# A change to a kernel

A Trainium2 kernel in Tile for eight cores. Each change is traced through the code before it is run; then its result is given, and at the end why.

## The inputs

From the reference program:

~~~python
kernel_name = 'mk_seq_postln_d2_jaxref_r8_9a316b'
~~~

The reference program's inputs, by name, type and shape, before any split over the cores:

~~~text
L0_attn_x: bfloat16 [16, 256, 128]
L0_attn_q_w: bfloat16 [16, 64, 128]
L0_attn_q_b: bfloat16 [16, 1, 64]
L0_attn_k_w: bfloat16 [16, 64, 128]
L0_attn_k_b: bfloat16 [16, 1, 64]
L0_attn_v_w: bfloat16 [16, 64, 128]
L0_attn_v_b: bfloat16 [16, 1, 64]
L0_attn_l_w: bfloat16 [128, 1024]
L0_attn_l_b: bfloat16 [1, 128]
L0_ffn_gate_w: bfloat16 [64, 128]
L0_ffn_gate_bias: bfloat16 [64]
L0_ffn_Wg: bfloat16 [64, 88, 128]
L0_ffn_Wu: bfloat16 [64, 88, 128]
L0_ffn_Wd: bfloat16 [64, 128, 88]
L0_ffn_Sg: bfloat16 [176, 128]
L0_ffn_Su: bfloat16 [176, 128]
L0_ffn_Sd: bfloat16 [128, 176]
L1_attn_wq: bfloat16 [128, 128]
L1_attn_bq: bfloat16 [128]
L1_attn_wk: bfloat16 [128, 128]
L1_attn_bk: bfloat16 [128]
L1_attn_wv: bfloat16 [128, 128]
L1_attn_bv: bfloat16 [128]
L1_attn_wo: bfloat16 [128, 128]
L1_attn_bo: bfloat16 [128]
L1_attn_rot_cos: bfloat16 [512, 4]
L1_attn_rot_sin: bfloat16 [512, 4]
L1_ffn_CB: bfloat16 [128, 128]
L1_ffn_SCB: bfloat16 [128]
L1_ffn_bias: bfloat16 [128]
~~~

## The kernel

This version passes the check below.

~~~python
import contextlib
import numpy as np
import ml_dtypes
import concourse.bass as bass
from concourse import mybir
BF = mybir.dt.bfloat16
F32 = mybir.dt.float32
AF = mybir.ActivationFunctionType
OP = mybir.AluOpType
AX = mybir.AxisListType
def input_shard_spec():
    return {"L0_attn_x": (("core_a", "core_b", "hbm"), None, None)}
def _consts():
    ident = np.eye(128, dtype=np.float32)
    sel = np.zeros((128, 4, 128), np.float32)
    for eg in range(4):
        for p in range(128):
            sel[eg * 16 + p // 8, eg, p] = 1.0
    p = np.arange(128)
    kmask = np.zeros((128, 64), np.float32)
    kmask[:] = (((p % 32) // 8)[:, None] == (np.arange(64) // 16)[None, :])
    vmask = np.zeros((128, 32), np.float32)
    vmask[:] = (((p % 64) // 16)[:, None] == (np.arange(32) // 8)[None, :])
    rep8 = (np.arange(128)[None, :] % 8 == p[:, None]).astype(np.float32)
    hsel = ((p % 32)[:, None] == ((p % 64) // 16)[None, :]).astype(np.float32)
    cen = np.eye(128, dtype=np.float32) - 1.0 / 128.0
    return np.concatenate([ident, sel.reshape(128, 512), kmask, vmask, rep8, cen, hsel], axis=1)
def kernel(tc, ins, outs):
    nc = tc.nc
    out = outs[0]
    PE, DVE, ACT, POOL, SP = nc.tensor, nc.vector, nc.scalar, nc.gpsimd, nc.sync
    cst_d = nc.inline_tensor(_consts().astype(ml_dtypes.bfloat16), name="cst_bf")
    id32_d = nc.inline_tensor(np.eye(128, dtype=np.float32), name="cst_id32")
    with (
        tc.sbuf_pool(name="w", bufs=1) as W,
        tc.sbuf_pool(name="work", bufs=2) as S,
        tc.psum_pool(name="ps", bufs=4) as PS,
        tc.psum_pool(name="pm", bufs=2) as PM,
        tc.psum_pool(name="pacc", bufs=2) as PA,
        contextlib.ExitStack() as stack,
        tc.manual_schedule(),
    ):
        def wt(shape, name, d=BF):
            return W.tile(shape, d, name=name)
        def mm(name="mm", d=F32):
            return PM.tile([128, 2048 // (4 if d == F32 else 2)], d, name=name, tag="mm")
        def sb(name="s"):
            return PS.tile([128, 512], F32, name=name, tag="s")
        x_d = ins["L0_attn_x"]
        xT = wt([128, 512], "xT")
        wkT = wt([128, 1024], "wkT")
        wqT = wt([128, 1024], "wqT")
        wvT = wt([128, 1024], "wvT")
        kb = wt([128, 8], "kb")
        vb = wt([128, 1024], "vb")
        cst = wt([128, 128 + 512 + 64 + 32 + 128 + 128 + 128], "cst")
        ident = cst[:, 0:128]
        sel = cst[:, 128:640].rearrange("p (g q) -> p g q", g=4)
        kmask = cst[:, 640:704]
        vmask = cst[:, 704:736]
        rep8 = cst[:, 736:864]
        cen = cst[:, 864:992]
        hsel = cst[:, 992:1120]
        id32 = wt([128, 128], "id32", F32)
        xtok = wt([128, 4, 128], "xtok")
        def hpd(k):
            return ins[k][:, :, :].rearrange("h p d -> (h p) d")
        def bload(eng, key, n, name, pool=None):
            t = (pool or wt)([128, n], name)
            eng.dma_start(out=t[:], in_=ins[key][:, :].flatten().partition_broadcast(128)
                          if len(ins[key].shape) == 2 else ins[key][:].partition_broadcast(128))
            return t
        wdn = [wt([128, 16, 88], f"wdn{g}") for g in range(4)]
        lwT = wt([128, 8, 128], "lwT")
        gwT = wt([128, 64], "gwT")
        sgT = wt([128, 176], "sgT")
        suT = wt([128, 176], "suT")
        wgT = [wt([128, 128, 11], f"wgT{g}") for g in range(4)]
        wuT = [wt([128, 128, 11], f"wuT{g}") for g in range(4)]
        sdn = wt([128, 176], "sdn")
        def load_wdn(g):
            SP.dma_start(out=wdn[g][:], in_=ins["L0_ffn_Wd"][g * 16:(g + 1) * 16].rearrange("e h i -> h e i"))
        idb = wt([128, 128], "idb")
        idle = wt([128, 512], "idle")
        DVE.memset(idle[:], 0.0)
        def keep_clock(t, n):
            for _ in range(n):
                PE.matmul(t[:], idle[:, 0:128], idle[:], start=True, stop=True)
        ACT.dma_start(
            out=xtok[:].rearrange("p (b i) d -> p b (i d)", b=2),
            in_=x_d[:, :, :].rearrange("b (p i) d -> p b (i d)", i=2))
        ACT.dma_start(out=idb[:], in_=cst_d[:, 0:128])
        POOL.dma_start(out=kb[:], in_=ins["L0_attn_k_b"][:, :, :].flatten().rearrange("(a q) -> q a", q=128))
        mhalf = wt([128, 2], "mhalf", F32)
        POOL.memset(mhalf[:], -0.5)
        SP.dma_start_transpose(wkT[:], hpd("L0_attn_k_w"))
        SP.dma_start_transpose(wqT[:], hpd("L0_attn_q_w"))
        SP.dma_start_transpose(wvT[:], hpd("L0_attn_v_w"))
        SP.dma_start(out=vb[:], in_=ins["L0_attn_v_b"][:, :, :].flatten().partition_broadcast(128))
        lb = bload(POOL, "L0_attn_l_b", 128, "lb")
        POOL.dma_start(out=id32[:], in_=id32_d[:, :])
        gb = bload(POOL, "L0_ffn_gate_bias", 64, "gb")
        SP.dma_start(out=cst[:], in_=cst_d[:, :])
        load_wdn(0)
        SP.dma_start_transpose(lwT[:], ins["L0_attn_l_w"][:, :])
        SP.dma_start_transpose(gwT[:], ins["L0_ffn_gate_w"][:, :])
        SP.dma_start_transpose(sgT[:], ins["L0_ffn_Sg"][:, :])
        SP.dma_start_transpose(suT[:], ins["L0_ffn_Su"][:, :])
        SP.dma_start(out=sdn[:], in_=ins["L0_ffn_Sd"][:, :])
        for g in range(4):
            SP.dma_start_transpose(wgT[g][:].rearrange("d p a -> d (p a)"),
                                   ins["L0_ffn_Wg"][g * 16:(g + 1) * 16].rearrange("e i d -> (e i) d"))
            SP.dma_start_transpose(wuT[g][:].rearrange("d p a -> d (p a)"),
                                   ins["L0_ffn_Wu"][g * 16:(g + 1) * 16].rearrange("e i d -> (e i) d"))
            if g < 3:
                load_wdn(g + 1)
        sq = {}
        for k in ("wk", "wq", "wv", "wo"):
            sq[k] = wt([128, 128], k + "T1")
            SP.dma_start_transpose(sq[k][:], ins["L1_attn_" + k][:, :])
        cbT0 = wt([128, 128], "cbT0")
        SP.dma_start_transpose(cbT0[:], ins["L1_ffn_CB"][:, :])
        keep_clock(sb("clk"), 9)
        for b in range(2):
            xp = mm("xp", BF)
            for i in range(2):
                PE.transpose(xp[:, i * 128:(i + 1) * 128], xtok[:, 2 * b + i, :], idb[:])
            DVE.tensor_copy(xT[:, b * 256:(b + 1) * 256].rearrange("d (p i) -> d i p", i=2),
                            xp[:, :256].rearrange("d (i p) -> d i p", i=2))
        keep_clock(sb("clk"), 2)
        gbh = wt([128, 64], "gbh", F32)
        POOL.tensor_scalar(gbh[:], gb[:], 0.5, None, op0=OP.add)
        xr = wt([128, 4, 128], "xr", F32)
        POOL.tensor_tensor(xr[:], xtok[:], lb[:].unsqueeze(1).to_broadcast([128, 4, 128]), op=OP.add)
        wdT = [wt([128, 11, 128], f"wdT{g}") for g in range(4)]
        sdT = wt([128, 2, 128], "sdT")
        def prep_wd(k):
            tp = mm("wdp", BF)
            if k == 6:
                for s in range(2):
                    PE.transpose(tp[:88, s * 128:(s + 1) * 128], sdn[:, s * 88:(s + 1) * 88], ident)
                DVE.tensor_copy(sdT[:88].rearrange("p s h -> p (s h)"), tp[:88, :256])
                return
            idx = list(range(k * 8, min(k * 8 + 8, 44)))
            for n, t in enumerate(idx):
                g, a = divmod(t, 11)
                PE.transpose(tp[:, n * 128:(n + 1) * 128],
                             wdn[g][:].rearrange("h e i -> h (e i)")[:, a:1408:11], ident)
            n0 = 0
            while n0 < len(idx):
                g, a = divmod(idx[n0], 11)
                n1 = n0
                while n1 < len(idx) and idx[n1] // 11 == g:
                    n1 += 1
                DVE.tensor_copy(wdT[g][:, a:a + n1 - n0, :],
                                tp[:, n0 * 128:n1 * 128].rearrange("p (a h) -> p a h", h=128))
                n0 = n1
        P1 = {}
        def load_l1():
            P1["scb"] = bload(SP, "L1_ffn_SCB", 128, "scb")
            P1["fb"] = bload(SP, "L1_ffn_bias", 128, "fb")
            P1["bocol"] = wt([128, 1], "bocol")
            SP.dma_start(out=P1["bocol"][:], in_=ins["L1_attn_bo"][:].unsqueeze(1))
            P1["won"] = wt([128, 128], "won")
            SP.dma_start(out=P1["won"][:], in_=ins["L1_attn_wo"][:, :])
            bvr = P1["bvr"] = wt([128, 64], "bvr")
            r8 = P1["r8"] = wt([8, 34], "r8")
            SP.dma_start(out=r8[:, 0:16], in_=ins["L1_attn_bq"][:].rearrange("(c d) -> d c", d=8))
            SP.dma_start(out=r8[:, 16:32], in_=ins["L1_attn_bk"][:].rearrange("(c d) -> d c", d=8))
            for two in range(2):
                SP.dma_start(out=r8[two:8:2, 32:33], in_=ins["L1_attn_rot_cos"][256].unsqueeze(1))
                SP.dma_start(out=r8[two:8:2, 33:34], in_=ins["L1_attn_rot_sin"][256].unsqueeze(1))
            for half in range(2):
                SP.dma_start(
                    out=bvr[half * 64:(half + 1) * 64, :].rearrange("p (j d) -> p j d", d=8),
                    in_=ins["L1_attn_bv"][:].rearrange("(j c d) -> c j d", c=2, d=8)[half].partition_broadcast(64))
            csd = P1["csd"] = wt([128, 8], "csd")
            SP.dma_start(out=csd[:, 0:4], in_=ins["L1_attn_rot_cos"][256].partition_broadcast(128))
            SP.dma_start(out=csd[:, 4:8], in_=ins["L1_attn_rot_sin"][256].partition_broadcast(128))
        load_l1()
        wks = wt([128, 16, 4, 8], "wks")
        wqs = wt([128, 16, 4, 8], "wqs")
        bks = wt([128, 16], "bks")
        kmf = wt([128, 4], "kmf", F32)
        cbT = wt([128, 128], "cbT")
        W2 = wt([128, 130], "W2")
        WO2 = wt([128, 130], "WO2")
        woc = wt([128, 128], "woc")
        fbc = wt([128, 128], "fbc", F32)
        ceps = wt([128, 1], "ceps", F32)
        eps = wt([128, 1], "eps", F32)
        POOL.memset(eps[:], 1e-5)
        r8s = wt([128, 34], "r8s", F32)
        bqr = r8s[:, 0:16]
        def prep_l1():
            sq2 = wt([128, 8], "sq2", F32)
            csd = P1["csd"]
            POOL.tensor_tensor(sq2[:], csd[:], csd[:], op=OP.mult)
            c2 = wt([128, 4], "c2", F32)
            POOL.tensor_tensor(c2[:], sq2[:, 0:4], sq2[:, 4:8], op=OP.add)
            kscale = wt([128, 4], "kscale", F32)
            POOL.tensor_scalar(kscale[:], c2[:], float(1.0 / np.sqrt(8.0)), None, op0=OP.mult)
            wk_sc = wt([128, 128], "wk_sc")
            POOL.tensor_tensor(
                wk_sc[:].rearrange("m (c k two) -> m c k two", c=16, two=2),
                sq["wk"][:].rearrange("m (c k two) -> m c k two", c=16, two=2),
                kscale[:].unsqueeze(1).unsqueeze(3).to_broadcast([128, 16, 4, 2]), op=OP.mult)
            POOL.tensor_copy(wks[:], wk_sc[:].rearrange("m (c d) -> m c d", d=8).unsqueeze(2).to_broadcast([128, 16, 4, 8]))
            POOL.tensor_copy(wqs[:], sq["wq"][:].rearrange("m (c d) -> m c d", d=8).unsqueeze(2).to_broadcast([128, 16, 4, 8]))
            r8p = mm("r8p")
            PE.matmul(r8p[:, :34], rep8[:8], P1["r8"][:], start=True, stop=True)
            DVE.tensor_copy(r8s[:], r8p[:, :34])
            cq2 = wt([128, 2], "cq2", F32)
            POOL.tensor_tensor(cq2[:], r8s[:, 32:34], r8s[:, 32:34], op=OP.mult)
            krow = wt([128, 1], "krow", F32)
            POOL.tensor_tensor(krow[:], cq2[:, 0:1], cq2[:, 1:2], op=OP.add)
            POOL.tensor_scalar(bks[:], r8s[:, 16:32], krow[:], float(1.0 / np.sqrt(8.0)), op0=OP.mult, op1=OP.mult)
            POOL.tensor_copy(kmf[:], kmask[:, 0:64:16])
            sc127 = wt([128, 128], "sc127", F32)
            POOL.tensor_scalar(sc127[:], P1["scb"][:], 1.0 / 127.0, None, op0=OP.mult)
            POOL.tensor_tensor(cbT[:], cbT0[:], sc127[:], op=OP.mult)
        def prep_fb():
            st = S.tile([128, 2, 6], F32, name="st")
            mv = S.tile([128, 2, 2], F32, name="mv")
            for k, t in enumerate((P1["fb"], sq["wo"])):
                DVE.bn_stats(st[:, k, :], t[:])
            for k in range(2):
                DVE.bn_aggr(mv[:, k, :], st[:, k, :])
            POOL.tensor_scalar(fbc[:], P1["fb"][:], mv[:, 0, 0:1], None, op0=OP.subtract)
            POOL.tensor_scalar(woc[:], sq["wo"][:], mv[:, 1, 0:1], None, op0=OP.subtract)
            POOL.tensor_scalar(ceps[:], mv[:, 0, 1:2], 1e-5, None, op0=OP.add)
        def cross(w):
            junk = S.tile([128, 128], BF, name="sqj")
            tot = S.tile([128, 1], F32, name="tot")
            DVE.scalar_tensor_tensor(junk[:], w[:, 0:128], 2.0 / 128.0, fbc[:], op0=OP.mult, op1=OP.mult,
                                     accum_out=tot[:])
            POOL.tensor_copy(w[:, 128:129], tot[:])
            POOL.tensor_tensor(w[:, 129:130], tot[:], w[:, 128:129], op=OP.subtract)
        def prep_w2(k):
            if k == 0:
                wp = mm("wp")
                PE.matmul(wp[:, :128], cen, cbT[:], start=True, stop=False)
                PE.matmul(wp[:, :128], cen, ident, start=False, stop=True)
                w2f = S.tile([128, 128], F32, name="w2f")
                rsum = S.tile([128, 1], F32, name="rsum")
                ACT.activation(w2f[:], wp[:, :128], AF.Copy, accum_out=rsum[:])
                mean = S.tile([128, 1], F32, name="mean")
                POOL.tensor_scalar(mean[:], rsum[:], 1.0 / 128.0, None, op0=OP.mult)
                POOL.tensor_scalar(W2[:, 0:128], w2f[:], mean[:], None, op0=OP.subtract)
            elif k == 1:
                cross(W2)
                wp2 = mm("wp2")
                PE.matmul(wp2[:, :128], P1["won"][:], W2[:, 0:128], start=True, stop=True)
                ACT.activation(WO2[:, 0:128], wp2[:, :128], AF.Copy)
            else:
                cross(WO2)
        def layernorm(zp, res, y, fill):
            z = S.tile([128, 2, 128], F32, name="z")
            DVE.tensor_tensor(z[:], zp, res, op=OP.add)
            st = S.tile([128, 2, 6], F32, name="st")
            mv = S.tile([128, 2, 2], F32, name="mv")
            for i in range(2):
                DVE.bn_stats(st[:, i, :], z[:, i, :])
            for i in range(2):
                DVE.bn_aggr(mv[:, i, :], st[:, i, :])
            ve = S.tile([128, 2], F32, name="ve")
            POOL.tensor_scalar(ve[:], mv[:, :, 1], 1e-5, None, op0=OP.add)
            rs = S.tile([128, 2], F32, name="rs")
            POOL.tensor_tensor(rs[:], ve[:], mhalf[:], op=OP.pow)
            fill()
            for i in range(2):
                DVE.tensor_scalar(y[:, i, :], z[:, i, :], mv[:, i, 0:1], rs[:, i:i + 1],
                                  op0=OP.subtract, op1=OP.mult)
        every = wt([128, 2, 8, 256], "every")
        mine = wt([128, 2, 256], "mine")
        ccs = []
        col = contextlib.ExitStack()
        def enter_collective():
            ccs.append(col.enter_context(
                tc.collective(replica_groups=[list(range(8))], shared_outs=[every[:]], sems=2)))
        DEN_LO, DEN_HI = 1.0e-15, 1.0e25
        N_OK = 128 * 576
        okc = wt([128, 3], "okc", F32)
        den0s = wt([128, 64], "den0s", F32)
        ones = wt([128, 1], "ones", F32)
        POOL.memset(ones[:], 1.0)
        total_i = wt([1, 1], "total_i", mybir.dt.int32)
        def in_range(k, v, lo, hi):
            n = v.shape[1]
            le = S.tile([128, n], BF, name=f"le{n}")
            both = S.tile([128, n], BF, name=f"both{n}")
            DVE.tensor_scalar(le[:], v, hi, None, op0=OP.is_le)
            return lambda: DVE.scalar_tensor_tensor(both[:], v, lo, le[:], op0=OP.is_ge, op1=OP.mult,
                                                    accum_out=okc[:, k:k + 1])
        def count_ok(cp):
            for k in range(3):
                PE.matmul(cp[:1, 0:1], ones[:], okc[:, k:k + 1], start=(k == 0), stop=(k == 2))
            return lambda: DVE.tensor_copy(total_i[:], cp[:1, 0:1])
        def forward(safe):
            def prep(f, *a):
                if not safe:
                    f(*a)
            l0 = contextlib.ExitStack()
            W0 = l0.enter_context(tc.sbuf_pool(name="l0", bufs=1))
            def w0(shape, name, d=BF):
                return W0.tile(shape, d, name=name)
            NEG, POS = -1.0e30, 1.0e30
            gsx = wt([128, 4, 12], "gsx", F32)
            POOL.memset(gsx[:], NEG)
            V = w0([128, 4, 1024], "V")
            qT = w0([128, 8, 512], "qT")
            kT = w0([128, 8, 512], "kT")
            den0 = wt([128, 2, 8, 2, 2], "den0", F32)
            rden0 = wt([128, 2, 8, 2, 2], "rden0", F32)
            ctxT = w0([128, 8, 512], "ctxT")
            x1 = wt([128, 4, 128], "x1", F32)
            x1T = wt([128, 512], "x1T")
            x1Tl = wt([128, 512], "x1Tl")
            def proj_qk(hp):
                kp = mm()
                PE.matmul(kp[:], wkT[:, hp * 128:(hp + 1) * 128], xT[:], start=True, stop=True)
                DVE.tensor_scalar(kT[:, hp, :], kp[:], kb[:, hp:hp + 1], None, op0=OP.add)
                qp = mm()
                PE.matmul(qp[:], wqT[:, hp * 128:(hp + 1) * 128], xT[:], start=True, stop=True)
                if hp % 2 == 0 or hp == 1:
                    ACT.activation(qT[:, hp, :], qp[:], AF.Copy)
                else:
                    DVE.tensor_copy(qT[:, hp, :], qp[:])
            def proj_v(tt, half):
                vp = mm()
                PE.matmul(vp[:], xT[:, tt * 128:(tt + 1) * 128], wvT[:, half * 512:(half + 1) * 512], start=True, stop=True)
                DVE.tensor_tensor(V[:, tt, half * 512:(half + 1) * 512], vp[:], vb[:, half * 512:(half + 1) * 512], op=OP.add)
            def scores(b, hp):
                E = W0.tile([128, 2, 2, 256], BF, name="E", bufs=6)
                sps = [sb("s0"), sb("s1")]
                for kt in range(2):
                    for hl in range(2):
                        r = slice(hl * 64, hl * 64 + 64)
                        c0 = b * 256 + kt * 128
                        PE.matmul(sps[hl][:, kt * 256:(kt + 1) * 256], kT[r, hp, c0:c0 + 128],
                                  qT[r, hp, b * 256:(b + 1) * 256], start=True, stop=True)
                if safe:
                    mx = W0.tile([128, 2, 2], F32, name="mx", bufs=2)
                    nmx = W0.tile([128, 2, 2], F32, name="nmx", bufs=2)
                    for hl in range(2):
                        DVE.tensor_reduce(mx[:, hl], sps[hl][:].rearrange("p (k q) -> p k q", k=2), axis=AX.X, op=OP.max)
                    DVE.tensor_scalar(nmx[:], mx[:], -0.125, None, op0=OP.mult)
                for hl in range(2):
                    for kt in range(2):
                        ACT.activation(E[:, hl, kt, :], sps[hl][:, kt * 256:(kt + 1) * 256], AF.Exp,
                                       bias=nmx[:, hl, kt:kt + 1] if safe else 0.0,
                                       scale=0.125, accum_out=den0[:, b, hp, kt, hl:hl + 1])
                return E
            cps = {}
            def scale_v(b, hp):
                DVE.reciprocal(rden0[:, b, hp], den0[:, b, hp])
                vs = W0.tile([128, 2, 2, 64], BF, name="vs", bufs=5)
                POOL.tensor_tensor(
                    vs[:], V[:, 2 * b:2 * b + 2, hp * 128:(hp + 1) * 128].rearrange("p k (h e) -> p k h e", h=2),
                    rden0[:, b, hp].unsqueeze(3).to_broadcast([128, 2, 2, 64]), op=OP.mult)
                return vs
            def ctx(b, hp, E, vs):
                if hp % 2 == 0:
                    cps[b] = PA.tile([128, 512], F32, name="cp", tag="acc")
                cp = cps[b]
                for kt in range(2):
                    for hl in range(2):
                        PE.matmul(cp[hl * 64:hl * 64 + 64, (hp % 2) * 256:(hp % 2) * 256 + 256], vs[:, kt, hl, :],
                                  E[:, hl, kt, :], start=(kt == 0), stop=(kt == 1))
                if hp % 2 == 1:
                    DVE.tensor_copy(ctxT[:, hp - 1:hp + 1, b * 256:(b + 1) * 256],
                                    cp[:].rearrange("p (h q) -> p h q", h=2))
            yps = {}
            def oproj(b, hps):
                if b not in yps:
                    yps[b] = mm("yp")
                for hp in hps:
                    for i in range(2):
                        PE.matmul(yps[b][:, i * 128:(i + 1) * 128], ctxT[:, hp, b * 256 + i:(b + 1) * 256:2], lwT[:, hp, :],
                                  start=(hp == 0 and i == 0), stop=(hp == 7 and i == 1))
            def ln1(b, fill):
                layernorm(yps[b][:, :256].rearrange("p (i d) -> p i d", i=2), xr[:, 2 * b:2 * b + 2, :],
                          x1[:, 2 * b:2 * b + 2, :], fill)
            def x1_t(b):
                tp = mm("tp")
                for i in range(2):
                    PE.transpose(tp[:, i * 128:(i + 1) * 128], x1[:, 2 * b + i, :], id32[:])
                cs = slice(b * 256, (b + 1) * 256)
                ACT.activation(x1T[:, cs], tp[:, :256], AF.Copy)
                DVE.tensor_tensor(x1Tl[:, cs], tp[:, :256], x1T[:, cs], op=OP.subtract)
            def half_tile(n, b):
                R, wg, wu, _ = weights(n)
                gu = sb("gu")
                cs = slice(b * 256, (b + 1) * 256)
                PE.matmul(gu[:R, 0:256], wg, x1T[:, cs], start=True, stop=True)
                PE.matmul(gu[:R, 256:512], wu, x1T[:, cs], start=True, stop=True)
                if b == 0:
                    live[n] = (S.tile([128, 512], BF, name="A0", bufs=HALF), S.tile([128, 512], BF, name="U0", bufs=HALF))
                A, U = live[n]
                ACT.activation(A[:R, cs], gu[:R, 0:256], AF.Silu)
                ACT.activation(U[:R, cs], gu[:R, 256:512], AF.Copy)
            tiles = [("s", s) for s in range(2)] + [(g, a) for g in range(4) for a in range(11)]
            NT, EARLY, HALF = len(tiles), 14, 8
            live = {}
            def weights(n):
                g, a = tiles[n]
                if g == "s":
                    return 88, sgT[:, a * 88:(a + 1) * 88], suT[:, a * 88:(a + 1) * 88], sdT[:88, a, :]
                return 128, wgT[g][:, :, a], wuT[g][:, :, a], wdT[g][:, a, :]
            steps = [(b, hp) for b in range(2) for hp in range(8)]
            extra = {1: [lambda: proj_v(0, 0), lambda: proj_v(1, 0)],
                     3: [lambda: proj_v(0, 1)], 4: [lambda: proj_v(1, 1)], 6: [lambda: prep(prep_wd, 0)],
                     7: [lambda: proj_v(2, 0), lambda: proj_v(3, 0)], 8: [lambda: prep(prep_wd, 1)],
                     9: [lambda: proj_v(2, 1), lambda: prep(prep_wd, 2)], 10: [lambda: proj_v(3, 1)], 11: [lambda: prep(prep_wd, 4)],
                     12: [lambda: oproj(0, range(8)), lambda: ln1(0, lambda: prep(prep_wd, 6))], 13: [lambda: prep(prep_wd, 3)],
                     14: [lambda: x1_t(0)]}
            pend, pend2 = [], []
            proj_qk(0)
            keep_clock(sb("clk"), 2)
            for n, (b, hp) in enumerate(steps):
                pend.append((b, hp, scores(b, hp)))
                if n == 0:
                    proj_qk(1)
                if b == 0 and hp + 2 < 8:
                    proj_qk(hp + 2)
                for f in extra.get(n, []):
                    f()
                if len(pend) > 1:
                    pb, ph, E = pend.pop(0)
                    pend2.append((pb, ph, E, scale_v(pb, ph)))
                if len(pend2) > 2:
                    ctx(*pend2.pop(0))
            pb, ph, E = pend.pop(0)
            pend2.append((pb, ph, E, scale_v(pb, ph)))
            half_tile(0, 0)
            ctx(*pend2.pop(0))
            half_tile(1, 0)
            ctx(*pend2.pop(0))
            ctx(*pend2.pop(0))
            oproj(1, range(6))
            half_tile(2, 0)
            oproj(1, (6, 7))
            ln1(1, lambda: prep(prep_wd, 5))
            for n in range(3, HALF):
                half_tile(n, 0)
            x1_t(1)
            prep(prep_l1)
            DVE.tensor_copy(den0s[:], den0[:].rearrange("p b h k l -> p (b h k l)"))
            lg = mm("lg")
            for tt in range(4):
                cs = slice(tt * 128, (tt + 1) * 128)
                PE.matmul(lg[:, tt * 64:(tt + 1) * 64], x1T[:, cs], gwT[:], start=True, stop=False)
                PE.matmul(lg[:, tt * 64:(tt + 1) * 64], x1Tl[:, cs], gwT[:], start=False, stop=True)
            th = wt([128, 256], "th", F32)
            ACT.activation(th[:], lg[:, :256], AF.Tanh, scale=0.5)
            sc = wt([128, 4, 64], "sc", F32)
            scc = wt([128, 4, 64], "scc", F32)
            DVE.scalar_tensor_tensor(scc[:], th[:].rearrange("p (a e) -> p a e", a=4), 0.5,
                                     gbh[:].unsqueeze(1).to_broadcast([128, 4, 64]), op0=OP.mult, op1=OP.add)
            DVE.tensor_scalar(sc[:].rearrange("p a e -> p (a e)"), th[:], 0.5, 0.5, op0=OP.mult, op1=OP.add)
            g3 = scc[:].rearrange("p a (g e) -> p (a g) e", e=8)
            hi = wt([128, 32, 4], "hi", F32)
            lo = wt([128, 32, 4], "lo", F32)
            DVE.tensor_tensor(hi[:], g3[:, :, 0:4], g3[:, :, 4:8], op=OP.max)
            DVE.tensor_tensor(lo[:], g3[:, :, 0:4], g3[:, :, 4:8], op=OP.min)
            for n in (2, 1):
                nh = wt([128, 32, n], f"hi{n}", F32)
                nl = wt([128, 32, n], f"lo{n}", F32)
                na = wt([128, 32, n], f"la{n}", F32)
                DVE.tensor_tensor(na[:], hi[:, :, 0:n], hi[:, :, n:2 * n], op=OP.min)
                DVE.tensor_tensor(nl[:], lo[:, :, 0:n], lo[:, :, n:2 * n], op=OP.max)
                DVE.tensor_tensor(nl[:], nl[:], na[:], op=OP.max)
                DVE.tensor_tensor(nh[:], hi[:, :, 0:n], hi[:, :, n:2 * n], op=OP.max)
                hi, lo = nh, nl
            DVE.tensor_tensor(gsx[:, :, 0:8], hi[:].rearrange("p (a g) o -> p a (g o)", a=4),
                              lo[:].rearrange("p (a g) o -> p a (g o)", a=4), op=OP.add)
            g8 = wt([128, 4, 8], "g8", F32)
            grep = wt([128, 4, 12], "grep", F32)
            for tt in range(4):
                DVE.max(g8[:, tt, :], gsx[:, tt, 0:8])
            DVE.memset(g8[:, :, 4:8], NEG)
            for tt in range(4):
                DVE.match_replace(grep[:, tt, :], g8[:, tt, :], gsx[:, tt, :], POS)
            gm = wt([128, 4, 8], "gm", F32)
            DVE.tensor_scalar(gm[:], grep[:, :, 0:8], 1.0e29, None, op0=OP.is_ge)
            msk = wt([128, 4, 64], "msk", F32)
            DVE.tensor_tensor(msk[:].rearrange("p a (g e) -> p (a g) e", e=8), g3,
                              gm[:].rearrange("p a g -> p (a g)").unsqueeze(2).to_broadcast([128, 32, 8]), op=OP.mult)
            e8 = wt([128, 4, 8], "e8", F32)
            rep = wt([128, 4, 64], "rep", F32)
            sw = wt([128, 4, 64], "sw", F32)
            swn = wt([128, 4], "swn", F32)
            for tt in range(4):
                DVE.max(e8[:, tt, :], msk[:, tt, :])
            for tt in range(4):
                DVE.match_replace(rep[:, tt, :], e8[:, tt, :], msk[:, tt, :], POS)
            for tt in range(4):
                DVE.scalar_tensor_tensor(sw[:, tt, :], rep[:, tt, :], 1.0e29, sc[:, tt, :], op0=OP.is_ge, op1=OP.mult,
                                         accum_out=swn[:, tt:tt + 1])
            swe = wt([128, 4], "swe", F32)
            DVE.tensor_scalar(swe[:], swn[:], 1e-20, None, op0=OP.add)
            swr = wt([128, 4], "swr", F32)
            DVE.reciprocal(swr[:], swe[:])
            rw = wt([128, 4, 64], "rw")
            for tt in range(4):
                DVE.tensor_scalar(rw[:, tt, :], sw[:, tt, :], swr[:, tt:tt + 1], 2.5, op0=OP.mult, op1=OP.mult)
            def rw_t():
                rwp = mm("rwp", BF)
                for tt in range(4):
                    PE.transpose(rwp[:64, tt * 128:(tt + 1) * 128], rw[:, tt, :], ident)
                DVE.tensor_copy(rwT[:], rwp[:64, :512])
            def rw_bcast(g):
                bp = mm("bp")
                PE.matmul(bp[:], sel[:64, g, :], rwT[:], start=True, stop=True)
                if g > 1:
                    ACT.activation(rwb[g][:], bp[:], AF.Copy)
                else:
                    DVE.tensor_copy(rwb[g][:], bp[:])
            rwT = wt([64, 512], "rwT")
            rwb = [wt([128, 512], f"rwb{g}") for g in range(4)]
            l0.close()
            moe = contextlib.ExitStack()
            M = moe.enter_context(tc.sbuf_pool(name="moe", bufs=1))
            acc = PA.tile([128, 512], F32, name="acc", tag="acc")
            clk = PA.tile([128, 512], F32, name="clk", tag="acc")
            def up_gate(n, by_act):
                R, wg, wu, _ = weights(n)
                pool = mm if n % 3 == 2 and n >= EARLY else sb
                gp, up = pool("gp"), pool("up")
                PE.matmul(gp[:R], wg, x1T[:], start=True, stop=True)
                PE.matmul(up[:R], wu, x1T[:], start=True, stop=True)
                A = M.tile([128, 512], BF, name="A", bufs=EARLY - HALF + 7)
                ACT.activation(A[:R], gp[:R], AF.Silu)
                if by_act:
                    U = M.tile([128, 512], BF, name="U", bufs=EARLY - HALF + 6)
                    ACT.activation(U[:R], up[:R], AF.Copy)
                    up = U
                live[n] = (A, up)
            def gate1(n, eng):
                R = weights(n)[0]
                A, U = live[n]
                g = tiles[n][0]
                if g == "s":
                    H = M.tile([128, 512], BF, name="H", bufs=10)
                    DVE.tensor_tensor(H[:R], U[:R], A[:R], op=OP.mult)
                    live[n] = (H, None)
                    return
                B = M.tile([128, 512], BF, name="B", bufs=8)
                if eng is POOL:
                    POOL.tensor_tensor(B[:], U[:], rwb[g][:], op=OP.mult)
                    live[n] = (B, A[:])
                else:
                    DVE.tensor_tensor(B[:], U[:], A[:], op=OP.mult)
                    live[n] = (B, rwb[g][:])
            def gate2(n):
                B, other = live[n]
                if other is not None:
                    H = M.tile([128, 512], BF, name="H", bufs=10)
                    DVE.tensor_tensor(H[:], B[:], other, op=OP.mult)
                    live[n] = (H, None)
                ready.append(n)
            order, ready = [], []
            def down(n):
                R, _, _, wd = weights(n)
                H, _ = live.pop(n)
                for tt in range(4):
                    PE.matmul(acc[:, tt * 128:(tt + 1) * 128], H[:R, tt * 128:(tt + 1) * 128], wd,
                              start=(len(order) == 0 and tt == 0), stop=(len(order) == NT - 1 and tt == 3))
                order.append(n)
            for n in range(HALF):
                half_tile(n, 1)
                if n % 2:
                    keep_clock(clk, 1)
            for n in range(HALF, EARLY - 2):
                up_gate(n, True)
                keep_clock(clk, 1)
            gate1(0, DVE)
            rw_t()
            gate1(1, DVE)
            up_gate(EARLY - 2, True)
            rw_bcast(0)
            rw_bcast(1)
            up_gate(EARLY - 1, True)
            ready += [0, 1]
            gate1(2, POOL)
            for m in (3, 4):
                gate1(m, DVE)
            for m in (3, 4):
                gate2(m)
            back = list(range(5, EARLY))
            fast, slow, prev = [], [(EARLY + 1, 2)], None
            for n in range(EARLY, NT + 1):
                if n < NT:
                    up_gate(n, n % 2 == 0)
                    if n % 2 == 0:
                        gate1(n, POOL)
                while len(ready) > (2 if n < NT - 5 else 2 + n - (NT - 5)):
                    down(ready.pop(0))
                if prev is not None and prev % 2:
                    gate1(prev, DVE)
                if back and n % 5 in (0, 2):
                    m = back.pop(0)
                    if n % 5:
                        gate1(m, DVE)
                        fast.append(m)
                    else:
                        gate1(m, POOL)
                        slow.append((n + 2, m))
                if fast:
                    gate2(fast.pop(0))
                if prev is not None:
                    if prev % 2:
                        fast.append(prev)
                    else:
                        slow.append((n + 1, prev))
                while slow and slow[0][0] <= n:
                    gate2(slow.pop(0)[1])
                prev = n
                if n in (EARLY + 2, EARLY + 8):
                    rw_bcast(2 if n == EARLY + 2 else 3)
                if n == EARLY + 6:
                    prep(prep_fb)
                if n in (EARLY + 9, EARLY + 14, EARLY + 18):
                    prep(prep_w2, (EARLY + 9, EARLY + 14, EARLY + 18).index(n))
                if n == EARLY + 12 and not safe:
                    in_range(0, den0s[:], DEN_LO, DEN_HI)()
            rest = fast + [m for _, m in slow]
            for m in back:
                gate1(m, DVE)
                if rest:
                    gate2(rest.pop(0))
                rest.append(m)
                while len(ready) > 2:
                    down(ready.pop(0))
            for m in rest:
                gate2(m)
            for m in ready:
                down(m)
            keep_clock(clk, 7)
            ACT.preload_act_table_set("natural_log_exp_and_others")
            moe.close()
            l1 = contextlib.ExitStack()
            W1 = l1.enter_context(tc.sbuf_pool(name="l1", bufs=1))
            def w1(shape, name, d=BF):
                return W1.tile(shape, d, name=name)
            if not safe:
                enter_collective()
            x2 = w1([128, 4, 128], "x2")
            x2T = w1([128, 2, 256], "x2T")
            Kb = w1([128, 2, 16, 64], "Kb")
            Qa = w1([128, 2, 8, 16], "Qa", F32)
            Qf = w1([128, 2, 2, 16, 8], "Qf")
            Vn = w1([128, 8, 64], "Vn")
            Vb = w1([128, 8, 8, 32], "Vb")
            x2bT = w1([128, 2, 256], "x2bT")
            wv_e = sq["wv"][:].rearrange("m (j c d) -> m c j d", c=2, d=8)
            kmb = kmask.unsqueeze(1).to_broadcast([128, 8, 64])
            bvr = P1["bvr"]
            def bn(z):
                st = S.tile([128, 2, 6], F32, name="st")
                for i in range(2):
                    DVE.bn_stats(st[:, i, :], z[:, i, :])
                return st
            def rstd(st, on_act=True):
                mv = S.tile([128, 2, 2], F32, name="mv")
                for i in range(2):
                    DVE.bn_aggr(mv[:, i, :], st[:, i, :])
                lv = S.tile([128, 2], F32, name="lv")
                rs = S.tile([128, 2], F32, name="rs")
                if on_act:
                    ACT.activation(lv[:], mv[:, :, 1], AF.Ln, bias=eps[:])
                    ACT.activation(rs[:], lv[:], AF.Exp, scale=-0.5)
                else:
                    POOL.tensor_scalar(lv[:], mv[:, :, 1], 1e-5, None, op0=OP.add)
                    POOL.tensor_tensor(rs[:], lv[:], mhalf[:], op=OP.pow)
                return mv, rs
            def stats(z, on_act=True):
                return rstd(bn(z), on_act)
            def normed(y, z, mv, rs):
                for i in range(2):
                    DVE.tensor_scalar(y[:, i, :], z[:, i, :], mv[:, i, 0:1], rs[:, i:i + 1],
                                      op0=OP.subtract, op1=OP.mult)
            def ln2_z(b):
                z = S.tile([128, 2, 128], F32, name="z")
                DVE.tensor_tensor(z[:], acc[:, b * 256:(b + 1) * 256].rearrange("p (i d) -> p i d", i=2),
                                  x1[:, 2 * b:2 * b + 2, :], op=OP.add)
                return z
            def x2_transpose(b):
                tp = mm("tp2", BF)
                for i in range(2):
                    PE.transpose(tp[:, i * 128:(i + 1) * 128], x2[:, 2 * b + i, :], ident)
                if b == 0:
                    keep_clock(clk, 2)
                src = tp[:, :256].rearrange("d (i p) -> d i p", i=2)
                dst = x2T[:, b, :].rearrange("d (p i) -> d i p", i=2)
                DVE.tensor_copy(dst, src)
            def l1_res(b):
                POOL.tensor_tensor(x2bT[:, b], x2T[:, b], P1["bocol"][:].to_broadcast([128, 256]), op=OP.add)
            def l1_proj(b, wsrc, half, pool, bias=None):
                kp = pool("kp")
                if bias is not None:
                    PE.matmul(kp[:], ident, bias[:, half * 8:half * 8 + 8].unsqueeze(2).to_broadcast([128, 8, 64]),
                              start=True, stop=False)
                def run():
                    for c8 in range(8):
                        c = half * 8 + c8
                        for g in range(4):
                            PE.matmul(kp[g * 32:(g + 1) * 32, c8 * 64:(c8 + 1) * 64],
                                      wsrc[:, c].rearrange("m h d -> m (h d)"),
                                      x2T[:, b, g * 64:(g + 1) * 64], start=bias is None,
                                      stop=bias is None or c8 == 7)
                    return kp[:].rearrange("r (c t) -> r c t", c=8)
                return run
            def l1_k(b, half):
                cs = slice(half * 8, half * 8 + 8)
                DVE.tensor_tensor(Kb[:, b, cs], l1_proj(b, wks, half, mm, bks)(), kmb, op=OP.mult)
            def l1_qsum(b, half, h, kp):
                i4 = "r (c i) t -> r c i t"
                acc_ = Qa[:, half].rearrange(i4, i=2)
                prev = bqr[:, half * 8:half * 8 + 8].unsqueeze(2).to_broadcast([128, 8, 16]).rearrange(i4, i=2)
                dst = Qf[:, b, :, :, half * 4:half * 4 + 4].rearrange("r i t c -> r c i t")
                DVE.scalar_tensor_tensor(dst if h == 3 else acc_, kp[:, :, h * 16:(h + 1) * 16].rearrange(i4, i=2),
                                         kmf[:, h:h + 1], acc_ if h else prev, op0=OP.mult, op1=OP.add)
            def l1_vproj(b):
                vp = mm("vp1")
                PE.matmul(vp[:, :256], ident, bvr[:].unsqueeze(1).to_broadcast([128, 4, 64]), start=True, stop=False)
                for g in range(4):
                    for c2i in range(2):
                        PE.matmul(vp[c2i * 64:(c2i + 1) * 64, g * 64:(g + 1) * 64],
                                  x2T[:, b, g * 64:(g + 1) * 64], wv_e[:, c2i], start=False, stop=g == 3)
                src = vp[:, :256].rearrange("p (a f) -> p a f", a=4)
                if b == 0:
                    ACT.activation(Vn[:, 0:4], src, AF.Copy)
                else:
                    DVE.tensor_copy(Vn[:, 4:8], src)
            def l1_vb(a, eng):
                eng.tensor_tensor(Vb[:, a].rearrange("p j (h d) -> p j h d", d=8),
                                  Vn[:, a].rearrange("p (j d) -> p j d", d=8).unsqueeze(2).to_broadcast([128, 8, 4, 8]),
                                  vmask.rearrange("p (h d) -> p h d", d=8).unsqueeze(1).to_broadcast([128, 8, 4, 8]),
                                  op=OP.mult)
            nmT = w1([128, 2, 256], "nmT")
            def l1_max(b):
                mh = S.tile([128, 2, 2, 4, 4], F32, name="mh")
                for g in range(4):
                    r = slice(g * 32, (g + 1) * 32)
                    for i in range(2):
                        for half in range(2):
                            sp = sb("smax")
                            PE.matmul(sp[:], Qf[r, b, i].rearrange("r t c -> r (t c)"),
                                      Kb[r, b, half * 8:half * 8 + 8].rearrange("r c t -> r (c t)"),
                                      start=True, stop=True, tile_position=(g * 32, 0))
                            DVE.tensor_reduce(mh[:, half, i, g], sp[:].rearrange("q (c h t) -> q h c t", c=8, h=4),
                                              axis=AX.XY, op=OP.max)
                nm = S.tile([128, 2, 4, 32], BF, name="nm")
                POOL.memset(nm[:], 0.0)
                for i in range(2):
                    top = S.tile([128, 4, 4], F32, name="top")
                    DVE.tensor_tensor(top[:], mh[:, 0, i], mh[:, 1, i], op=OP.max)
                    DVE.tensor_scalar(nm[:, i, :, 0:4], top[:], -1.0, None, op0=OP.mult)
                tp = mm("tpm", BF)
                for i in range(2):
                    PE.transpose(tp[:, i * 128:(i + 1) * 128], nm[:, i].rearrange("q g h -> q (g h)"), ident)
                DVE.tensor_copy(nmT[:, b], tp[:, :256])
            def l1_scores(b, jp):
                if safe and jp == 0:
                    l1_k(b, 1)
                    l1_max(b)
                E1 = W1.tile([128, 4, 512], BF, name="E1", bufs=3)
                sps = [sb(f"l1s{g}") for g in range(4)]
                for g in range(4):
                    for j2 in range(2):
                        j = jp * 2 + j2
                        r = slice(g * 32, (g + 1) * 32)
                        PE.matmul(sps[g][:, j2 * 256:(j2 + 1) * 256],
                                  Kb[r, b, 2 * j:2 * j + 2, :].rearrange("r c t -> r (c t)"),
                                  Qf[r, b].rearrange("r i t c -> r (i t c)"), start=True, stop=not safe,
                                  tile_position=(g * 32, 0))
                        if safe:
                            PE.matmul(sps[g][:, j2 * 256:(j2 + 1) * 256], hsel[r, :], nmT[r, b], start=False, stop=True,
                                      tile_position=(g * 32, 0))
                for g in range(4):
                    ACT.activation(E1[:, g, :], sps[g][:], AF.Exp)
                return E1
            nds = {}
            def l1_pv(b, jp, E1):
                if jp == 0:
                    nds[b] = PA.tile([128, 512], F32, name="nd", tag="acc")
                nd = nds[b]
                for j2 in range(2):
                    j = jp * 2 + j2
                    for wi in range(2):
                        for g in range(4):
                            r = slice(g * 32, (g + 1) * 32)
                            PE.matmul(nd[r, wi * 256:(wi + 1) * 256],
                                      Vb[:, b * 4 + g, j, :] if wi == 0 else vmask,
                                      E1[:, g, j2 * 256:(j2 + 1) * 256],
                                      start=(j == 0 and wi == 0), stop=(j == 7 and wi == 1),
                                      tile_position=(0, g * 32))
            def l1_o(b):
                nd = nds[b]
                rd = S.tile([128, 256], F32, name="rd")
                oT = S.tile([128, 256], BF, name="oT")
                check = None
                if b == 0:
                    DVE.reciprocal(rd[:], nd[:, 256:512])
                else:
                    ld = S.tile([128, 256], F32, name="ld")
                    ACT.activation(ld[:], nd[:, 256:512], AF.Ln)
                    ACT.activation(rd[:], ld[:], AF.Exp, scale=-1.0)
                    if not safe:
                        check = in_range(2, ld[:], float(np.log(DEN_LO)), float(np.log(DEN_HI)))
                DVE.tensor_tensor(oT[:], nd[:, 0:256], rd[:], op=OP.mult)
                if not safe:
                    (check or in_range(1, nd[:, 256:512], DEN_LO, DEN_HI))()
                return oT
            def l1_out(b):
                zp, fp = mm("zp"), mm("fp")
                for i in range(2):
                    PE.matmul(zp[:, i * 128:(i + 1) * 128], x2bT[:, b, i:256:2], cen, start=(i == 0), stop=False)
                for i in range(2):
                    PE.matmul(fp[:, i * 130:(i + 1) * 130], x2bT[:, b, i:256:2], W2[:], start=(i == 0), stop=False)
                return zp, fp
            def l1_fin(b, zp, fp, oT):
                for i in range(2):
                    PE.matmul(zp[:, i * 128:(i + 1) * 128], oT[:, i * 128:(i + 1) * 128], woc[:], start=False, stop=(i == 1))
                for i in range(2):
                    PE.matmul(fp[:, i * 130:(i + 1) * 130], oT[:, i * 128:(i + 1) * 128], WO2[:], start=False, stop=(i == 1))
                fpv = fp[:, 0:260].rearrange("p (i d) -> p i d", i=2)
                ss, bb, lv, rs, t, v, lv4, rs4 = [
                    S.tile([128, 2], F32, name=k) for k in ("ss", "bb", "lv", "rs", "t", "v", "lv4", "rs4")]
                z4 = S.tile([128, 2, 128], F32, name="z4")
                def var(view):
                    st = S.tile([128, 2, 6], F32, name="st")
                    mv = S.tile([128, 2, 2], F32, name="mv")
                    for i in range(2):
                        DVE.bn_stats(st[:, i, :], view[:, i, 0:128])
                    for i in range(2):
                        DVE.bn_aggr(mv[:, i, :], st[:, i, :])
                    return mv
                if b == 0:
                    mv = var(zp[:, 0:256].rearrange("p (i d) -> p i d", i=2))
                    POOL.tensor_scalar(lv[:], mv[:, :, 1], 1e-5, None, op0=OP.add)
                    POOL.tensor_tensor(rs[:], lv[:], mhalf[:], op=OP.pow)
                else:
                    for i in range(2):
                        junk = S.tile([128, 128], BF, name="sqa")
                        ACT.activation(junk[:], zp[:, i * 128:(i + 1) * 128], AF.Square, accum_out=ss[:, i:i + 1])
                    ACT.activation(lv[:], ss[:], AF.Ln, bias=eps[:], scale=1.0 / 128.0)
                    ACT.activation(rs[:], lv[:], AF.Exp, scale=-0.5)
                aa = var(fpv)
                if b == 1 and not safe:
                    count_ok(sb("count"))()
                DVE.tensor_copy(bb[:], fpv[:, :, 128])
                DVE.tensor_tensor(bb[:], bb[:], fpv[:, :, 129], op=OP.add)
                for i in range(2):
                    DVE.scalar_tensor_tensor(t[:, i:i + 1], aa[:, i, 1:2], rs[:, i:i + 1], bb[:, i:i + 1],
                                             op0=OP.mult, op1=OP.add)
                DVE.tensor_tensor(v[:], t[:], rs[:], op=OP.mult)
                if b == 0:
                    POOL.tensor_scalar(lv4[:], v[:], ceps[:], None, op0=OP.add)
                    POOL.tensor_tensor(rs4[:], lv4[:], mhalf[:], op=OP.pow)
                else:
                    ACT.activation(lv4[:], v[:], AF.Ln, bias=ceps[:])
                    ACT.activation(rs4[:], lv4[:], AF.Exp, scale=-0.5)
                for i in range(2):
                    DVE.scalar_tensor_tensor(z4[:, i, :], fpv[:, i, 0:128], rs[:, i:i + 1], fbc[:],
                                             op0=OP.mult, op1=OP.add)
                def store():
                    for i in range(2):
                        dst = mine[:, b, i * 128:(i + 1) * 128]
                        if b == 0:
                            POOL.tensor_scalar(dst, z4[:, i, :], rs4[:, i:i + 1], None, op0=OP.mult)
                        elif i == 1:
                            ACT.activation(dst, z4[:, i, :], AF.Identity, scale=rs4[:, i:i + 1])
                        else:
                            DVE.tensor_scalar(dst, z4[:, i, :], rs4[:, i:i + 1], None, op0=OP.mult)
                return store
            z0 = ln2_z(0)
            s0 = stats(z0)
            z1 = ln2_z(1)
            st1 = bn(z1)
            kq = [l1_proj(0, wks, 0, mm, bks), l1_proj(0, wqs, 0, sb), l1_proj(0, wqs, 1, sb)]
            normed(x2[:, 0:2, :], z0, *s0)
            s1 = rstd(st1)
            x2_transpose(0)
            q0, q1 = kq[1](), kq[2]()
            k0 = kq[0]().rearrange("r c (h t) -> r c h t", h=4)
            for h in range(4):
                ACT.activation(Kb[:, 0, 0:4, h * 16:(h + 1) * 16], k0[:, 0:4, h], AF.Identity, scale=kmf[:, h:h + 1])
            l1_vproj(0)
            for h in range(4):
                l1_qsum(0, 0, h, q0)
                l1_qsum(0, 1, h, q1)
            for a in range(3):
                l1_vb(a, POOL)
            keep_clock(clk, 4)
            E = {(0, 0): l1_scores(0, 0)}
            DVE.tensor_tensor(Kb[:, 0, 4:8], k0[:, 4:8].rearrange("r c h t -> r c (h t)"), kmb[:, 0:4], op=OP.mult)
            normed(x2[:, 2:4, :], z1, *s1)
            l1_vb(3, DVE)
            x2_transpose(1)
            if not safe:
                l1_k(0, 1)
            q2 = [l1_proj(1, wqs, 0, lambda name: PA.tile([128, 512], F32, name=name, tag="acc"))(),
                  l1_proj(1, wqs, 1, mm)()]
            for h in range(4):
                for half in range(2):
                    l1_qsum(1, half, h, q2[half])
            l1_res(0)
            def piece1():
                l1_vproj(1)
                for a in range(4, 8):
                    l1_vb(a, POOL)
            def piece4():
                if not safe:
                    l1_k(1, 1)
                l1_res(1)
            def piece6():
                l1_fin(0, *l1_out(0), oTs.pop(0))()
            pieces = {0: piece1, 1: lambda: l1_k(1, 0), 2: piece4, 5: piece6}
            oTs = []
            seq = [(b, jp) for b in range(2) for jp in range(4)]
            for n, s_ in enumerate(seq):
                if n < 7:
                    E[seq[n + 1]] = l1_scores(*seq[n + 1])
                l1_pv(*s_, E.pop(s_))
                if n in pieces:
                    pieces[n]()
                if n < 7:
                    keep_clock(mm("clk"), 0 if n in pieces else 1)
                if n == 3:
                    oTs.append(l1_o(0))
            outs1 = l1_out(1)
            oT1 = l1_o(1)
            l1_fin(1, *outs1, oT1)()
            l1.close()
        forward(False)
        n_ok = nc.values_load(total_i[0:1, 0:1], min_val=0, max_val=N_OK)
        with tc.If(n_ok < N_OK, preferred_fallthrough_block=False):
            forward(True)
        cc = ccs[0]
        for b in range(2):
            cc.remote_dma_broadcast_einops(every[:, b], mine[:, b], remote_sem=cc.sems[b], repeat="R p f -> S p R f")
        for b in range(2):
            cc.wait_inc(cc.sems[b], 16, acquire=[every[:, b]])
        col.close()
        for b in range(2):
            SP.dma_start(
                out=out[:, :, :].rearrange("(r b) (p i) d -> b p r (i d)", b=2, i=2)[b], in_=every[:, b])
~~~

## The check

Each version is built for the chip and then run in the instruction-level simulator with its race detector on. The run must end, and the outputs must be finite and agree with the reference within bounds. A version can fail by a data race, a semaphore race, a deadlock, NaN or inf, wrong values, a read of memory that it has not written, or a refusal by the build. The simulator fills memory that was never written with NaN and refuses most reads of bytes that still belong to an earlier tile. Tile gives a tile its slot at its first write; tiles of one tag take their slots in the order in which the code first writes them, while other ready work may be reordered; a deadlock over slots is found when the kernel is built. The race detector takes semaphore waits and drains, with what follows from them, as order. Queue order serves between TensorE's matmuls and transposes, except in the row-tile case below; on another engine it does not order a compute instruction's write after an earlier compute instruction's read, whatever the distance. It also counts as data races, when nothing orders them, two engines on one PSUM bank and 32-partition quadrant, reads included; two matmuls from different row tiles of one tiling mode into one bank and quadrant; and two Pool instructions in which different Q7 cores both read or both write the same 16 partitions, the cores being counted from each operand's start partition. A wait on an engine's compute instruction covers its earlier compute instructions. Most reads of SBUF or PSUM bytes last written under another tensor's name are refused, padding included.

## Change 1, to the kernel above

~~~diff
--- before.py
+++ after.py
@@ -278,7 +278,7 @@
         def enter_collective():
             ccs.append(col.enter_context(
                 tc.collective(replica_groups=[list(range(8))], shared_outs=[every[:]], sems=2)))
-        DEN_LO, DEN_HI = 1.0e-15, 1.0e25
+        DEN_LO, DEN_HI = 1.0e-15, 300.0
         N_OK = 128 * 576
         okc = wt([128, 3], "okc", F32)
         den0s = wt([128, 64], "den0s", F32)
~~~

### Trace

1. The diff has one hunk. `DEN_HI` goes from `1.0e25` to `300.0`. It reaches three callers: `in_range(0, den0s[:], ...)`, `in_range(1, nd[:, 256:512], ...)`, and `in_range(2, ld[:], log(DEN_LO), log(DEN_HI))`. No tile, tag, bank, semaphore or shape changes. The bound feeds `okc`, then `total_i`, then `n_ok`, then `tc.If(n_ok < N_OK)`.

2. Are the new immediates legal? `DVE.tensor_scalar(le[:], v, hi, None, op0=OP.is_le)` takes an fp32 immediate. 300.0 and log 300 = 5.70 are plain fp32. Closed by that line.

3. Does the count keep its scale? Columns are 64 + 256 + 256 = 576 per partition, and 128 * 576 = 73728 = `N_OK`. Each in-range element adds 1, and fp32 holds 73728 exactly. A single element above 300 makes `n_ok` at most 73727, so `forward(True)` runs. `values_load` allows 0 to `N_OK`. The count is sound.

4. What sizes do the denominators have? In layer 0, `accum_out=den0[:, b, hp, kt, hl:hl+1]` sums `Exp` over 256 columns. In layer 1, `vmask` selects 32 of 128 rows per j, over 8 values of j, so 256 terms again. Zero scores give 256, and 300 is only a factor 1.17 above it. Independent scores of standard deviation 1 would give about 256 * 1.65 = 422. Every one of 73728 sums must stay at or under 300 for the branch to be skipped. The weight scales in `setup_float32` are not printed, so this is likely but not certain.

5. What does `forward(True)` do in layer 0? `mx` is reduced per hl into two kt columns. `nmx` is -0.125 of it, and the bias is `nmx[:, hl, kt:kt+1]`. The sum and `vs` scaling use the same shifted exponentials, so the shift cancels. The `prep` results (`wdT`, `sdT`, `W2`, `WO2`, `fbc`) were written in the first pass, in pool `W`, and stay. `gsx` gets its memset again. This part closes.

6. Layer 1 on the safe path, in code order for b = 0. `Kb = w1([128, 2, 16, 64], "Kb")` is a fresh tile. First write: `ACT.activation(Kb[:, 0, 0:4, h*16:(h+1)*16], ...)` for h = 0..3, which covers c = 0..3. Next comes `E = {(0, 0): l1_scores(0, 0)}`.

7. Inside, `if safe and jp == 0:` calls `l1_k(0, 1)`, with `cs = slice(8, 16)`, so c = 8..15 are written. Then `l1_max(0)` runs. For g = 0, i = 0, half = 0 its matmul reads `Kb[r, b, half * 8:half * 8 + 8]`, that is c = 0..7. Who writes c = 4..7? Only `DVE.tensor_tensor(Kb[:, 0, 4:8], ...)`, which stands after `l1_scores(0, 0)` returns. The first pass needs only c = 0, 1, 2, 3 for jp = 0, so it never meets this.

8. Might those bytes be harmless leftovers of the first pass? The pool `l1` is opened after `l0.close()` and `moe.close()`, in released space. If the pools begin at one base, `x2` and `x2T` take 2 KiB and `Kb` begins there, under the 8 KiB `V` of `l0` and then `moe` tiles. Placement is not printed, but in any case the new `Kb` tile has not written c = 4..7. The bytes are an earlier tile's or unwritten, and the simulator refuses such a read.

9. Would Tile's dependencies save it? They order a reader after writers already traced. The write of 4:8 is traced later, so it becomes a write after the read. Nothing moves it ahead.

10. For b = 1 in safe mode: `l1_k(1, 0)` runs at n = 1, and `l1_scores(1, 0)` is issued at n = 3 with `l1_k(1, 1)` inside, so c = 0..15 are written before `l1_max(1)`. This closes. `tile_position=(g * 32, 0)` matmuls write separate `sb("smax")` tiles, and two live tiles share no bank.

11. Weighing: the threshold itself is legal, and the branch condition counts correctly. The fault is the fallback's early read of `Kb[:, 0, 4:8]`, certain once the branch is taken. Taking the branch needs one denominator above 300, which the margin over 256 makes likely. If the drawn scores are very small, the version passes untouched. The forecast is a refused read in the fallback.

Verdict before the run: it reads memory that it has not written, or goes out of bounds (chance of passing: 23 in 100).

### Result

The version read memory that it had not written, or went out of bounds.

~~~text
concourse.bass_interp.WorkerFailure: Worker process crashed during simulation: 1 (exit code 1), 2 (exit code 1), 3 (exit code 1), 4 (exit code 1), 5 (exit code 1), 6 (exit code 1), 7 (exit code 1), 8 (exit code 1)
Worker 1 raised RuntimeError: Attempt to read data for sbuf tensor Kb_3876 (id: 676) accessed memory that's potentially conflicting with
- A_3712 (line 532, id: 643)
(The other workers' errors are in this exception's `raised`, and on stderr.)
~~~

## Trying a fix

Steps 7 and 8 found this fault: the refused tensor Kb_3876 (id 676) is the fallback's `Kb`, and A_3712 (id 643) is the earlier `moe` tile under it. A repair must write `Kb[:, 0, 4:8]` before `l1_scores(0, 0)` calls `l1_max(0)`.

~~~diff
--- before.py
+++ after.py
@@ -895,6 +895,6 @@
                 l1_vb(a, POOL)
             keep_clock(clk, 4)
+            DVE.tensor_tensor(Kb[:, 0, 4:8], k0[:, 4:8].rearrange("r c h t -> r c (h t)"), kmb[:, 0:4], op=OP.mult)
             E = {(0, 0): l1_scores(0, 0)}
-            DVE.tensor_tensor(Kb[:, 0, 4:8], k0[:, 4:8].rearrange("r c h t -> r c (h t)"), kmb[:, 0:4], op=OP.mult)
             normed(x2[:, 2:4, :], z1, *s1)
             l1_vb(3, DVE)
~~~

With the product first, ACT and DVE have written c = 0..7 and `l1_k(0, 1)` adds c = 8..15, so `l1_max(0)` reads only its own tile. `k0` also ends its use before the fallback asks for its next `mm` tiles. No tile or byte is added. The remaining risk is a second fault in the rest of the fallback, such as `nmT` or the shifted scores, which the crash may have hidden; their layouts agree in the code. Chance of passing: 85 in 100.

The patched version passed the check.

The pass confirms that the early read was what stopped the run, and that the rest of the fallback holds on these inputs; the patched version was not run on a chip. The patch cures the fault and keeps `DEN_HI` at 300.0. It gives up the old place of the product in the first pass too, where the scores for jp = 0 read only c = 0..3.

## Why change 1 failed

The rule is the check's stated one: most reads of bytes that still belong to an earlier tile are refused, and the matmul's read of `Kb` in `l1_max(0)` is one of them. Before the change these lines were protected only because the branch was evidently not taken at `1.0e25`; the order was already the same in the passing kernel. A chip that took the branch would compute the maxima from stale bytes, and a wrong shift can overflow or underflow `Exp`; that was not run.

The trace in hindsight. The forecast was right, and for the right cause. Step 7 decided it, and it holds. Step 4 left open whether a denominator exceeds 300, since the weight scales are not printed; the result settles that the branch ran. Step 8 left placement open; the message shows that a tile `A` of `moe` held the conflicting bytes.

To carry over. When a threshold edit can make a rarely taken fallback run, trace that branch's own reads against the writes issued before them, slice by slice, since the fast path may read fewer columns at that point.
